# A change to a kernel

A Trainium2 kernel in raw Bass. Each change is traced through the code before it is run; then its result is given, and at the end why.

## The inputs

The reference program's inputs, by name, type and shape:

~~~text
x: float32 [32, 128, 512]
fside_16xSxS_0: float32 [16, 128, 128]
cond_64: float32 [32, 64]
mask_BxS_bk0: bool [32, 128]
mask_BxS_bf1: bool [32, 128]
L0_cond_g_in: float32 [512]
L0_cond_null_attn_bias: float32 [16]
L0_cond_Wq: float32 [512, 1024]
L0_cond_Wkv: float32 [512, 128]
L0_cond_Wo: float32 [1024, 512]
L0_cond_g_out: float32 [512]
L1_cond_g_norm: float32 [512]
L1_cond_Wq: float32 [512, 1024]
L1_cond_Wkv: float32 [512, 128]
L1_cond_q_scale: float32 [64]
L1_cond_k_scale: float32 [64]
L1_cond_null_attn_bias: float32 [16]
L1_cond_w0: float32 [1, 512]
L1_cond_b0: float32 [512]
L1_cond_g0: float32 [512]
L1_cond_w1: float32 [512, 512]
L1_cond_b1: float32 [512]
L1_cond_g1: float32 [512]
L1_cond_w2: float32 [512, 16]
L1_cond_b2: float32 [16]
L1_cond_Wout: float32 [1024, 512]
L1_cond_g_out: float32 [512]
~~~

## The kernel

This version passes the check below. Parts that the changes do not touch are left out, as marked.

~~~python
from contextlib import ExitStack
import concourse.bass as bass
from concourse import mybir
ALU = mybir.AluOpType
ACT = mybir.ActivationFunctionType
AX = mybir.AxisListType
F32 = mybir.dt.float32
F32R = mybir.dt.float32r
I32 = mybir.dt.int32
U8 = mybir.dt.uint8
P = 128
B = 32
D = 512
H = 16
DH = 64
INNER = H * DH
LAYERS = 2
N = LAYERS * B
KC = D // P
OC = INNER // P
QKV = INNER + 2 * DH
W = QKV + H
G = 4
HG = H // G
PARTS = [(0, 6), (6, 6), (12, 4)]
EPS = 1e-5
TINY = 1e-24
BIG = 1e38
LOWEST = -3.4e38
FIRST, LAST = 3, B - 4
def part_columns(p):
    first, count = PARTS[p]
    return first * DH, (W if p == len(PARTS) - 1 else (first + count) * DH)
def count(m, d=0):
    layer, b = m
    return b + (layer * B + 1 + d)
def wait(e, sem, m, d=0, by=1):
    value = count(m, d) * by
    if not (isinstance(value, int) and value <= 0):
        e.wait_ge(sem, value)
def wait_in_layer1(e, sem, m, d=0):
# ... lines 42 to 47 stand in the diff
    def straight(first, last):
        for n in range(first, last):
            if between:
                between(n)
            step(lambda d, n=n: ((n + d) // B, (n + d) % B) if 0 <= n + d < N else None)
    straight(-3, FIRST)
# ... lines 54 to 60 stand in the diff
    table = nc.dram_tensor("bias_table", (H, P, 2 * P), F32, kind="Internal").ap()
    x_of = [x, x_mid]
    out_of = [x_mid, out]
    with ExitStack() as ctx:
        def sb(name, shape, dt=F32):
            return ctx.enter_context(nc.sbuf_tensor(name, shape, dt))
        def psum(name):
            return ctx.enter_context(nc.psum_tensor(name, [P, 512], F32))
        def sem(name):
            return ctx.enter_context(nc.semaphore(name))
        def sems(name, n):
            return [sem(f"{name}{i}") for i in range(n)]
# ... lines 73 to 79 left out
        bias = sb("bias", [P, LAYERS, H, P])
        mask = sb("mask", [P, LAYERS, B, P], U8)
        g_in_sb = sb("g_in_sb", [P, LAYERS, KC])
        g_out_sb = sb("g_out_sb", [P, LAYERS, D])
# ... lines 84 to 93 left out
        minus_half = sb("minus_half", [P, 8])
        x_in = sb("x_in", [P, D])
        x_res = sb("x_res", [P, D])
        xn = sb("xn", [P, D])
        xt_h = sb("xt_h", [P, KC, P], F32R)
        xt_l = sb("xt_l", [P, KC, P], F32R)
        q_nat = sb("q_nat", [P, INNER])
# ... lines 101 to 114 stand in the diff
        null_s = sb("null_s", [P, H])
        nns_next = sb("nns_next", [P, H])
        nns = sb("nns", [P, H])
# ... lines 118 to 120 left out
        kt_l = sb("kt_l", [P, 2, P], F32R)
        v_h = sb("v_h", [P, 2 * P], F32R)
# ... lines 123 to 137 stand in the diff
        ot_h = sb("ot_h", [P, OC, P], F32R)
        ot_l = sb("ot_l", [P, OC, P], F32R)
        y_out = sb("y_out", [P, 2, D])
        y_t, x_out = y_out[:, 0, :], y_out[:, 1, :]
        w1_sb = sb("w1_sb", [P, KC, D])
        w2_sb = sb("w2_sb", [P, KC, H])
        b2_col = sb("b2_col", [H, 1])
        pos_i = sb("pos_i", [P, 1], I32)
# ... lines 146 to 155 stand in the diff
        bank_q = [psum("bank_q0"), psum("bank_q1")]
        bank_o = psum("bank_o")
        bank_t = psum("bank_t")
        bank_y = psum("bank_y")
# ... lines 160 to 177 left out
        wo_ready = sem("wo_ready")
        net_step = sem("net_step")
# ... lines 180 to 189 stand in the diff
        xt_ready = sem("xt_ready")
        q_psum = sems("q_psum", 3)
        q_copied = sem("q_copied")
        squares_ready = sems("squares_ready", 3)
        q_sum = sems("q_sum", 3)
        q_clamp = sems("q_clamp", 3)
        q_norm = sems("q_norm", 3)
        q_done = sems("q_done", 3)
        null_s_done = sem("null_s_done")
        nns_next_ready = sem("nns_next_ready")
        nns_ready = sem("nns_ready")
        qt_psum = sems("qt_psum", 2)
        qt_h_ready = sems("qt_h_ready", 2)
        qt_ready = sems("qt_ready", 2)
# ... lines 204 to 208 left out
        mask_ready = sem("mask_ready")
        bias_ready = sems("bias_ready", G)
# ... lines 211 to 219 stand in the diff
        pt_h_ready = sems("pt_h_ready", G)
        pt_ready = sems("pt_ready", G)
        pv_psum = sems("pv_psum", G)
# ... lines 223 to 232 stand in the diff
        SMALL_LOADS = 6 + 2 * LAYERS
        ROW_LOADS = 2 * LAYERS
# ... lines 235 to 240 left out
        def _(e):
# ... lines 242 to 260 left out
            for layer in range(LAYERS):
                e.dma_start(g_out_sb[:, layer, :], row(g_out[layer]).broadcast_to([P, D])).then_inc(rows_loaded, 16)
                m = (mask0, mask1)[layer].rearrange("(a b) s -> a b s", a=1)
                e.dma_start(mask[:, layer, :, :], m.broadcast_to([P, B, P])).then_inc(rows_loaded, 16)
# ... lines 265 to 273 stand in the diff
                if (m := at(3)) is not None:
                    wait(e, xn_ready, m, -1)
# ... lines 276 to 281 stand in the diff
                    load_wq(1)
                if n == 0:
                    e.wait_ge(wo_ready, 1)
                    load_wo(1)
                    e.wait_ge(net_step, TABLE)
                    e.dma_start(table, table_sb.unsqueeze(1).broadcast_to([H, P, 2 * P])).then_inc(table_stored, 16)
                if n == 1:
                    e.wait_ge(table_stored, 16)
                    shifted = bass.AP(table.tensor, P - 1, [[2 * P - 1, P], [2 * P * P, H], [1, P]])
# ... lines 291 to 293 left out
            e.wait_ge(x_stored, 16 * N)
        @block.gpsimd
        def _(e):
            e.memset(ident[:, :], 0.0).then_inc(consts_ready, 1)
            e.memset(minus_half[:, :], -0.5).then_inc(consts_ready, 1)
            e.iota(pos_i[:, :], pattern=[[0, 1]], base=P - 1, channel_multiplier=-1).then_inc(consts_ready, 1)
            e.wait_ge(consts_ready, 3)
            e.affine_select(out=ident[:, :], in_=ident[:, :], compare_op=ALU.not_equal, fill=1.0, base=0,
# ... lines 302 to 310 stand in the diff
            def masked_bias(m, g):
                if opens_layer(m) and g == 0:
# ... lines 313 to 318 left out
                wait(e, s_ready[(g + 2) % G], m, -1 if g < 2 else 0)
                e.tensor_tensor(bias_g[:, g % 2, :, :], bias[:, m[0], HG * g:HG * (g + 1), :],
                                mask_row[:, :].unsqueeze(1).broadcast_to([P, HG, P]), ALU.add)\
                    .then_inc(bias_ready[g], 1)
            def normalise(m, g):
# ... lines 324 to 365 stand in the diff
            def net_load(dst, src):
                e.dma_start(dst, src).then_inc(net_loaded, 16)
# ... lines 368 to 380 left out
            def net_copy(tp, copy):
                e.wait_ge(net_step, tp)
                e.activation(net_t, bank_t[:, :].rearrange("p (c t) -> p c t", c=KC), ACT.Copy).then_inc(net_step, 1)
            def project_weights(layer):
                e.wait_ge(wq_loaded, 16 * WQ_LOADS * (layer + 1))
                e.wait_ge(small_loaded, 16 * SMALL_LOADS)
                if layer:
                    e.wait_ge(q_psum[2], B)
                for c in range(KC):
                    e.activation(wq_h[:, c, 0:QKV], wq_raw[:, c, :], ACT.Copy, scale=g_in_sb[:, layer, c:c + 1])\
                        .then_inc(wq_h_ready, 1)
                e.wait_ge(null_ready, KC * (layer + 1))
                for c in range(KC):
                    e.activation(wq_h[:, c, QKV:W], w_null[:, c, :], ACT.Copy, scale=g_in_sb[:, layer, c:c + 1])\
                        .then_inc(wn_h_ready, 1)
            def output_weights(layer):
                e.wait_ge(wo_loaded, 16 * WO_LOADS * (layer + 1))
                if layer:
                    e.wait_ge(wo_half[1], B)
                for c in range(OC):
                    e.activation(wo_h[:, c, :], wo_raw[:, c, :], ACT.Copy).then_inc(wo_h_ready, 1)
            def split_xt(m):
                wait(e, xt_psum, m)
                wait(e, q_psum[2], m, -1)
                e.activation(xt_h[:, :, :], bank_t[:, :].rearrange("p (c t) -> p c t", c=KC), ACT.Copy)\
                    .then_inc(xt_h_ready, 1)
            def q_out(m, p):
                first, n = PARTS[p]
# ... lines 409 to 418 left out
            def split_qt(m, half):
                wait(e, qt_psum[half], m)
                wait(e, s_psum[2 * half + 1], m, -1)
                e.activation(qt_h[:, 4 * half:4 * half + 4, :], bank_t[:, :].rearrange("p (c t) -> p c t", c=4),
                             ACT.Copy).then_inc(qt_h_ready[half], 1)
            def split_kt(m):
                wait(e, kt_psum, m)
                wait(e, s_psum[3], m, -1)
                for half in range(2):
                    r = slice(half * DH, (half + 1) * DH)
                    last = e.activation(kt_h[r, half, :], bank_t[r, 0:P], ACT.Copy)
                last.then_inc(kt_h_ready, 1)
            def split_v(m):
                wait(e, q_done[2], m)
                wait(e, pv_psum[3], m, -1)
                v2 = v_h[:, 0:2 * P].rearrange("p (a b d) -> p a b d", a=2, b=2)
                for half in range(2):
# ... lines 436 to 449 stand in the diff
                e.activation(pt_h[:, g % 2, :, :], bank_p[:, :].rearrange("p (h i) -> p h i", h=HG), ACT.Copy)\
                    .then_inc(pt_h_ready[g], 1)
            def split_ot(m, half):
                wait(e, pv_psum[2 * half + 1], m)
                wait(e, wo_half[half], m, -1)
# ... lines 455 to 494 stand in the diff
                if n == B + 1:
                    output_weights(1)
            net_silu(GAIN1, EXP1)
            net_copy(TP1, TCOPY1)
            net_silu(GAIN2, EXP2)
            net_copy(TP2, TCOPY2)
            project_weights(0)
            output_weights(0)
            stream(e, step, between)
        @block.vector
# ... lines 505 to 510 stand in the diff
            e.wait_ge(small_loaded, 16 * SMALL_LOADS)
            e.tensor_scalar(null_kn[:, 0, :], null_k[:, :], DH ** -0.5, None, ALU.mult)
            e.tensor_tensor(nk_sq[:, :], null_k[:, :], null_k[:, :], ALU.mult).then_inc(nk_step, 1)
            e.scalar_tensor_tensor(out=k_mul[:, :], in0=k_mul[:, :], scalar=8.0, in1=qs[:, :], op0=ALU.mult,
                                   op1=ALU.mult).then_inc(nk_step, 1)
# ... lines 516 to 518 left out
            e.tensor_scalar(nk_ss[:, 0:1], nk_ss[:, 1:2], TINY, None, ALU.max).then_inc(nk_step, 1)
# ... lines 520 to 538 left out
            def project_weights(layer):
                if layer:
                    e.wait_ge(q_psum[2], B)
                for c in range(KC):
                    e.wait_ge(wq_h_ready, KC * layer + c + 1)
# ... lines 544 to 546 left out
                for c in range(KC):
                    e.wait_ge(wn_h_ready, KC * layer + c + 1)
                    last = e.scalar_tensor_tensor(out=wq_l[:, c, QKV:W], in0=w_null[:, c, :],
                                                  scalar=g_in_sb[:, layer, c:c + 1],
                                                  in1=wq_h[:, c, QKV:W].bitcast(F32),
                                                  op0=ALU.mult, op1=ALU.subtract)
                last.then_inc(wq_ready, 1)
            def output_weights(layer):
                for c in range(OC):
# ... lines 556 to 570 stand in the diff
                e.wait_ge(net_step, exp)
                e.tensor_scalar(net_e, net_e, 1.0, None, ALU.add).then_inc(net_step, 1)
                e.wait_ge(net_step, plus)
                e.reciprocal(net_e, net_e).then_inc(net_step, 1)
                e.wait_ge(net_step, rec)
                e.tensor_tensor(net, net, net_e, ALU.mult).then_inc(net_step, 1)
            def net_table():
# ... lines 578 to 580 left out
                e.wait_ge(net_step, POS)
                e.scalar_tensor_tensor(out=net, in0=w0_b, scalar=pos[:, :], in1=b0_b, op0=ALU.mult, op1=ALU.add)\
                    .then_inc(net_step, 1)
                net_norm(PRE1, ST1, MV1, VE1, RSTD1, CEN1, GAIN1, g_b[0])
                net_silu(EXP1, PLUS1, REC1, SILU1)
                e.wait_ge(net_step, MM1)
                e.tensor_tensor(net, bank_y[:, :], b1_b, ALU.add).then_inc(net_step, 1)
                net_norm(PRE2, ST2, MV2, VE2, RSTD2, CEN2, GAIN2, g_b[1])
                net_silu(EXP2, PLUS2, REC2, SILU2)
# ... lines 590 to 607 stand in the diff
                e.tensor_tensor(xt_l[:, :, :], bank_t[:, :].rearrange("p (c t) -> p c t", c=KC),
                                xt_h[:, :, :].bitcast(F32), ALU.subtract).then_inc(xt_ready, 1)
            def q_sums(m, p):
                if m[0] == 0:
                    return
                first, n = PARTS[p]
                n += p == 2
# ... lines 615 to 623 stand in the diff
                if m[0] == 1:
                    wait_in_layer1(e, q_norm[p], m)
                    wait(e, qt_psum[1], m, -1)
                    last = e.tensor_tensor(
# ... lines 628 to 630 left out
                    if p < 2:
                        last.then_inc(q_done[p], 1)
# ... lines 633 to 655 left out
            def split_qt(m, half):
                wait(e, qt_h_ready[half], m)
                e.tensor_tensor(qt_l[:, 4 * half:4 * half + 4, :], bank_t[:, :].rearrange("p (c t) -> p c t", c=4),
                                qt_h[:, 4 * half:4 * half + 4, :].bitcast(F32), ALU.subtract)\
                    .then_inc(qt_ready[half], 1)
            def split_kt(m):
                wait(e, kt_h_ready, m)
                for half in range(2):
                    r = slice(half * DH, (half + 1) * DH)
                    last = e.tensor_tensor(kt_l[r, half, :], bank_t[r, 0:P], kt_h[r, half, :].bitcast(F32), ALU.subtract)
                last.then_inc(kt_ready, 1)
            def split_v(m):
                wait(e, v_h_ready, m)
                h2 = v_h[:, :].rearrange("p (a b d) -> p a b d", a=2, b=2)
                l2 = v_l[:, :].rearrange("p (a b d) -> p a b d", a=2, b=2)
                for half in range(2):
                    last = e.tensor_tensor(l2[:, half, half, :], v_raw[:, :], h2[:, half, half, :].bitcast(F32),
                                           ALU.subtract)
                last.then_inc(v_ready, 1)
            def take_null_scores(m):
                wait(e, nns_next_ready, m)
                e.tensor_copy(nns[:, :], nns_next[:, :]).then_inc(nns_ready, 1)
            def take_mask(m):
                if opens_layer(m):
                    e.wait_ge(rows_loaded, 16 * ROW_LOADS)
                wait(e, bias_ready[3], m, -1)
                e.tensor_scalar(mask_row[:, :], mask[:, m[0], m[1], :], -1.0, BIG, ALU.add, ALU.mult)\
                    .then_inc(mask_ready, 1)
            def scores(m, g):
                hs = slice(HG * g, HG * (g + 1))
# ... lines 686 to 711 stand in the diff
                                pt_h[:, g % 2, :, :].bitcast(F32), ALU.subtract).then_inc(pt_ready[g], 1)
            def split_ot(m, half):
                cs = slice(4 * half, 4 * half + 4)
                wait(e, ot_h_ready[half], m)
# ... lines 716 to 795 stand in the diff
                if n == B - 1:
                    project_weights(1)
                if n == B + 1:
                    output_weights(1)
            net_table()
            null_columns(0, y_out[:, :, :].rearrange("p a n -> p (a n)"))
            project_weights(0)
            output_weights(0)
            stream(e, step, between)
        @block.tensor
        def _(e):
            e.wait_ge(consts_ready, 4)
            def product(out, passes):
                for k, (a, b) in enumerate(passes):
                    last = e.matmul(out, a, b, start=(k == 0), stop=(k == len(passes) - 1))
                return last
            def net_transposes(silu, tp):
                e.wait_ge(net_step, silu)
                for c in range(KC):
                    last = e.transpose(bank_t[:, c * P:(c + 1) * P], net[:, c * P:(c + 1) * P], ident[:, :])
# ... lines 816 to 822 left out
            def transpose_x(m):
                wait(e, xn_ready, m)
                if opens_layer(m) and m[0] == 0:
                    e.wait_ge(net_step, TABLE)
                else:
                    wait(e, kt_ready, m, -1)
                for c in range(KC):
                    last = e.transpose(bank_t[:, c * P:(c + 1) * P], xn[:, c * P:(c + 1) * P], ident[:, :])
                last.then_inc(xt_psum, 1)
# ... lines 832 to 859 left out
            def transpose_k(m):
                wait(e, qt_ready[1], m)
                e.transpose(bank_t[:, 0:P], k_nat[:, :, :].rearrange("p a d -> p (a d)"), ident[:, :])\
                    .then_inc(kt_psum, 1)
            def scores(m, g):
# ... lines 865 to 870 left out
                for j in range(2):
                    c = 2 * g + j
                    last = product(bank_s[g % 2][:, j * 2 * P:(j + 1) * 2 * P],
                                   [(qt_h[:, c, :], kh), (qt_h[:, c, :], kl), (qt_l[:, c, :], kh)])
                last.then_inc(s_psum[g], 1)
            def transpose_p(m, g):
                wait(e, p_ready[g], m)
                wait(e, pt_ready[(g + 3) % G], m, -1 if g == 0 else 0)
                for j in range(HG):
                    last = e.transpose(bank_p[:, j * P:(j + 1) * P], p_sb[:, g % 2, j, :], ident[:, :])
                last.then_inc(pt_psum[g], 1)
            def attend(m, g):
# ... lines 883 to 891 left out
                    passes += [(vh, ph), (vl, ph), (vh, pl)]
                o = bank_o[:, (g % 2) * 2 * P:(g % 2 + 1) * 2 * P].rearrange("p (c i) -> p c i", c=2)
                product(o, passes).then_inc(pv_psum[g], 1)
            def output(m, c0, c1):
                if opens_layer(m) and c0 == 0:
                    e.wait_ge(wo_ready, m[0] + 1)
                if c0 == 0:
                    wait(e, y_out_of_psum, m, -1)
                if c0 % 4 == 0:
                    wait(e, ot_ready[c0 // 4], m)
                for c in range(c0, c1):
                    for k, (a, b) in enumerate(((ot_h, wo_h), (ot_h, wo_l), (ot_l, wo_h))):
                        last = e.matmul(bank_y[:, :], a[:, c, :], b[:, c, :], start=(c == 0 and k == 0),
                                        stop=(c == OC - 1 and k == 2))
# ... lines 906 to 956 stand in the diff
        "L1_cond_g_norm", "L1_cond_Wq", "L1_cond_Wkv", "L1_cond_q_scale", "L1_cond_k_scale",
# ... lines 958 to 980 left out
~~~

## The check

Each version is built for the chip and then run in the instruction-level simulator with its race detector on. The run must end, and the outputs must be finite and agree with the reference within bounds. A version can fail by a data race, a semaphore race, a deadlock, NaN or inf, wrong values, a read of memory that it has not written, or a refusal by the build. The simulator fills memory that was never written with NaN and refuses most reads of bytes that still belong to an earlier tile. The race detector takes semaphore waits and drains, with what follows from them, as order. Queue order serves between TensorE's matmuls and transposes, except in the row-tile case below; on another engine it does not order a compute instruction's write after an earlier compute instruction's read, whatever the distance. It also counts as data races, when nothing orders them, two engines on one PSUM bank and 32-partition quadrant, reads included; two matmuls from different row tiles of one tiling mode into one bank and quadrant; and two Pool instructions in which different Q7 cores both read or both write the same 16 partitions, the cores being counted from each operand's start partition. A wait on an engine's compute instruction covers its earlier compute instructions. Most reads of SBUF or PSUM bytes last written under another tensor's name are refused, padding included.

## Change 1, to the kernel above

~~~diff
--- before.py
+++ after.py
@@ -42,6 +42,8 @@
     value = m[1] + (1 + d)
     if not (isinstance(value, int) and value <= 0):
         e.wait_ge(sem, value)
+def step_count(at):
+    return count(at(3)) if at(3) is not None else count(at(-1), 4)
 def opens_layer(m):
     return isinstance(m[1], int) and m[1] == 0
 def stream(e, step, between=None):
@@ -54,7 +56,7 @@
     for layer in range(LAYERS):
         with e.Fori(FIRST, LAST + 1) as i:
             step(lambda d: (layer, i + d))
-        straight(layer * B + LAST + 1, (layer + 1) * B + FIRST if layer + 1 < LAYERS else N + 2)
+        straight(layer * B + LAST + 1, (layer + 1) * B + FIRST if layer + 1 < LAYERS else N + 1)
 def build(nc, x, bias0, cond, mask0, mask1, g_in, null_bias, wq, wkv, wo, g_out, q_scale, k_scale,
           w0, b0, g0, w1, b1, g1, w2, b2, out):
     x_mid = nc.dram_tensor("x_mid", (B, P, D), F32, kind="Internal").ap()
@@ -101,14 +103,10 @@
         squares = sb("squares", [P, 6 * DH])
         k_nat = sb("k_nat", [P, 2, DH])
         v_raw = sb("v_raw", [P, DH])
-        ln_st = sb("ln_st", [P, 6])
-        ln_mv = sb("ln_mv", [P, 2])
-        ln_ve = sb("ln_ve", [P, 1])
-        ln_rstd = sb("ln_rstd", [P, 1])
-        y_st = sb("y_st", [P, 6])
-        y_mv = sb("y_mv", [P, 2])
-        y_ve = sb("y_ve", [P, 1])
-        y_rstd = sb("y_rstd", [P, 1])
+        moments = sb("moments", [P, 2, 6])
+        mean_var = sb("mean_var", [P, 2, 2])
+        var_eps = sb("var_eps", [P, 2])
+        rstd = sb("rstd", [P, 2])
         ss = sb("ss", [P, H + 1])
         ssc = sb("ssc", [P, H + 1])
         rnorm = sb("rnorm", [P, H + 1])
@@ -123,15 +121,12 @@
         v_l = sb("v_l", [P, 2 * P], F32R)
         mask_row = sb("mask_row", [P, P])
         bias_g = sb("bias_g", [P, 2, HG, P])
-        s_sb = sb("s_sb", [P, 2, HG, P])
+        s_sb = sb("s_sb", [P, 2, HG, P + 1])
         mx = sb("mx", [P, H])
         neg_m = sb("neg_m", [P, H])
-        d_null = sb("d_null", [P, H])
-        p_null = sb("p_null", [P, H])
         esum = sb("esum", [P, H])
-        den = sb("den", [P, H])
         rden = sb("rden", [P, H])
-        p_raw = sb("p_raw", [P, 2, HG, P])
+        p_raw = sb("p_raw", [P, 2, HG, P + 1])
         p_sb = sb("p_sb", [P, 2, HG, P])
         pt_h = sb("pt_h", [P, 2, HG, P], F32R)
         pt_l = sb("pt_l", [P, 2, HG, P], F32R)
@@ -146,10 +141,10 @@
         pos = sb("pos", [P, 1])
         table_sb = squares[0:H, 0:2 * P]
         flat = lambda t: t[:, :, :, :].rearrange("p a h j -> p a (h j)")
-        w0_b, b0_b = flat(p_raw)[:, 0, :], flat(p_raw)[:, 1, :]
+        w0_b, b0_b = flat(p_raw)[:, 0, 0:D], flat(p_raw)[:, 1, 0:D]
         g_b, b1_b = [flat(p_sb)[:, 0, :], flat(p_sb)[:, 1, :]], q_nat[:, 0:D]
-        net = flat(s_sb)[:, 0, :]
-        net_t = flat(s_sb)[:, 1, :].rearrange("p (c t) -> p c t", c=KC)
+        net = flat(s_sb)[:, 0, 0:D]
+        net_t = flat(s_sb)[:, 1, 0:D].rearrange("p (c t) -> p c t", c=KC)
         net_e = q_nat[:, D:2 * D]
         bank_s = [psum("bank_s0"), psum("bank_s1")]
         bank_p = psum("bank_p")
@@ -180,10 +175,11 @@
         x_loaded = sem("x_loaded")
         res_loaded = sem("res_loaded")
         x_stored = sem("x_stored")
-        ln_st_done = sem("ln_st_done")
-        ln_mv_done = sem("ln_mv_done")
-        ln_ve_done = sem("ln_ve_done")
-        ln_rstd_done = sem("ln_rstd_done")
+        x_moments = sem("x_moments")
+        y_moments = sem("y_moments")
+        mean_var_done = sem("mean_var_done")
+        var_eps_done = sem("var_eps_done")
+        rstd_done = sem("rstd_done")
         xn_ready = sem("xn_ready")
         xt_psum = sem("xt_psum")
         xt_h_ready = sem("xt_h_ready")
@@ -211,9 +207,7 @@
         s_psum = sems("s_psum", G)
         s_ready = sems("s_ready", G)
         neg_m_ready = sems("neg_m_ready", G)
-        d_null_ready = sems("d_null_ready", G)
         exp_ready = sems("exp_ready", G)
-        den_ready = sems("den_ready", G)
         rden_ready = sems("rden_ready", G)
         p_ready = sems("p_ready", G)
         pt_psum = sems("pt_psum", G)
@@ -223,10 +217,6 @@
         ot_h_ready = sems("ot_h_ready", 2)
         ot_ready = sems("ot_ready", 2)
         wo_half = sems("wo_half", 2)
-        y_st_done = sem("y_st_done")
-        y_mv_done = sem("y_mv_done")
-        y_ve_done = sem("y_ve_done")
-        y_rstd_done = sem("y_rstd_done")
         y_out_of_psum = sem("y_out_of_psum")
         x_out_ready = sem("x_out_ready")
         WQ_LOADS, WO_LOADS = 2, 1
@@ -265,9 +255,6 @@
             e.dma_start(bias[:, 0, :, :], bias0.rearrange("h i j -> i h j")).then_inc(bias0_loaded, 16)
             load_wo(0)
             def step(at):
-                if (m := at(-2)) is not None:
-                    wait(e, x_out_ready, m)
-                    e.dma_start(out_of[m[0]][m[1]], x_out).then_inc(x_stored, 16)
                 if (m := at(-1)) is not None:
                     wait(e, x_out_ready, m, -1)
                     e.dma_start(x_res[:, :], x_of[m[0]][m[1]]).then_inc(res_loaded, 16)
@@ -276,6 +263,9 @@
                     if m[0] == 1:
                         e.wait_ge(x_stored, (m[1] + 1) * 16)
                     e.dma_start(x_in[:, :], x_of[m[0]][m[1]]).then_inc(x_loaded, 16)
+                if (m := at(-1)) is not None:
+                    wait(e, x_out_ready, m)
+                    e.dma_start(out_of[m[0]][m[1]], x_out).then_inc(x_stored, 16)
             def between(n):
                 if n == -1:
                     e.wait_ge(wq_ready, 1)
@@ -302,9 +292,9 @@
                             pattern=[[-1, P]], channel_multiplier=1).then_inc(consts_ready, 1)
             e.wait_ge(nk_step, 4)
             e.tensor_tensor(nk_ss[:, 1:2], nk_ss[:, 0:1], minus_half[:, 0:1], ALU.pow).then_inc(nk_step, 1)
-            for ve, rstd in ((VE1, RSTD1), (VE2, RSTD2)):
+            for ve, done in ((VE1, RSTD1), (VE2, RSTD2)):
                 e.wait_ge(net_step, ve)
-                e.tensor_tensor(ln_rstd[:, :], ln_ve[:, :], minus_half[:, 0:1], ALU.pow).then_inc(net_step, 1)
+                e.tensor_tensor(rstd[:, 0:1], var_eps[:, 0:1], minus_half[:, 0:1], ALU.pow).then_inc(net_step, 1)
             e.wait_ge(bias0_loaded, 16)
             e.affine_select(out=bias[:, 0, :, :], in_=bias[:, 0, :, :], compare_op=ALU.is_ge, fill=-BIG, base=0,
                             pattern=[[0, H], [-1, P]], channel_multiplier=1).then_inc(causal_ready, 1)
@@ -324,42 +314,37 @@
                 wait(e, rden_ready[g], m)
                 wait(e, pt_psum[(g + 2) % G], m, -1 if g < 2 else 0)
                 r = rden[:, HG * g:HG * (g + 1)].unsqueeze(2).broadcast_to([P, HG, P])
-                e.tensor_tensor(p_sb[:, g % 2, :, :], p_raw[:, g % 2, :, :], r, ALU.mult).then_inc(p_ready[g], 1)
+                e.tensor_tensor(p_sb[:, g % 2, :, :], p_raw[:, g % 2, :, 0:P], r, ALU.mult).then_inc(p_ready[g], 1)
             def norms(m, p):
                 if m[0] == 0:
                     return
                 first, n = PARTS[p]
                 n += p == 2
+                wait_in_layer1(e, q_sum[p], m)
+                e.tensor_scalar(ssc[:, first:first + n], ss[:, first:first + n], TINY, None, ALU.max)\
+                    .then_inc(q_clamp[p], 1)
                 wait_in_layer1(e, q_clamp[p], m)
                 e.tensor_tensor(rnorm[:, first:first + n], ssc[:, first:first + n], minus_half[:, 0:n], ALU.pow)\
                     .then_inc(q_norm[p], 1)
+            def inverse_deviations(at):
+                e.wait_ge(var_eps_done, step_count(at))
+                e.tensor_tensor(rstd[:, :], var_eps[:, :], minus_half[:, 0:2], ALU.pow).then_inc(rstd_done, 1)
             def step(at):
-                m, after, prev, later = at(0), at(1), at(-1), at(2)
-                if prev is not None:
-                    normalise(prev, 3)
-                if m is not None:
-                    masked_bias(m, 1)
-                if later is not None:
-                    wait(e, ln_ve_done, later)
-                    e.tensor_tensor(ln_rstd[:, :], ln_ve[:, :], minus_half[:, 0:1], ALU.pow).then_inc(ln_rstd_done, 1)
-                if m is not None:
-                    normalise(m, 0)
-                if after is not None:
-                    norms(after, 0)
-                if m is not None:
-                    masked_bias(m, 2)
-                    normalise(m, 1)
-                if after is not None:
-                    norms(after, 1)
-                if m is not None:
-                    masked_bias(m, 3)
-                    normalise(m, 2)
-                if after is not None:
-                    norms(after, 2)
-                    masked_bias(after, 0)
-                if prev is not None:
-                    wait(e, y_ve_done, prev)
-                    e.tensor_tensor(y_rstd[:, :], y_ve[:, :], minus_half[:, 0:1], ALU.pow).then_inc(y_rstd_done, 1)
+                def on(d, stage, *which):
+                    if at(d) is not None:
+                        stage(at(d), *which)
+                on(0, masked_bias, 2)
+                on(0, masked_bias, 3)
+                on(0, normalise, 0)
+                on(1, masked_bias, 0)
+                on(1, norms, 0)
+                on(0, normalise, 1)
+                on(1, masked_bias, 1)
+                on(0, normalise, 2)
+                on(1, norms, 1)
+                inverse_deviations(at)
+                on(0, normalise, 3)
+                on(1, norms, 2)
             stream(e, step)
         @block.scalar
         def _(e):
@@ -436,14 +421,13 @@
                     last = e.activation(v2[:, half, half, :], v_raw[:, :], ACT.Copy)
                 last.then_inc(v_h_ready, 1)
             def exps(m, g):
-                wait(e, d_null_ready[g], m)
+                wait(e, neg_m_ready[g], m)
                 wait(e, p_ready[(g + 2) % G], m, -1 if g < 2 else 0)
                 for j in range(HG):
                     h = HG * g + j
-                    e.activation(p_raw[:, g % 2, j, :], s_sb[:, g % 2, j, :], ACT.Exp, bias=neg_m[:, h:h + 1],
-                                 accum_out=esum[:, h:h + 1])
-                e.activation(p_null[:, HG * g:HG * (g + 1)], d_null[:, HG * g:HG * (g + 1)], ACT.Exp)\
-                    .then_inc(exp_ready[g], 1)
+                    last = e.activation(p_raw[:, g % 2, j, :], s_sb[:, g % 2, j, :], ACT.Exp, bias=neg_m[:, h:h + 1],
+                                        accum_out=esum[:, h:h + 1])
+                last.then_inc(exp_ready[g], 1)
             def split_pt(m, g):
                 wait(e, pt_psum[g], m)
                 wait(e, pv_psum[(g + 2) % G], m, -1 if g < 2 else 0)
@@ -455,40 +439,27 @@
                 e.activation(ot_h[:, 4 * half:4 * half + 4, :], bank_o[:, :].rearrange("p (c t) -> p c t", c=4),
                              ACT.Identity, bias=null_v_col[:, :]).then_inc(ot_h_ready[half], 1)
             def step(at):
-                m, after, prev, later = at(0), at(1), at(-1), at(2)
-                if prev is not None:
-                    split_ot(prev, 0)
-                if m is not None:
-                    exps(m, 0)
-                if prev is not None:
-                    split_pt(prev, 3)
-                if after is not None:
-                    q_out(after, 0)
-                if m is not None:
-                    exps(m, 1)
-                    split_pt(m, 0)
-                if after is not None:
-                    q_out(after, 1)
-                if prev is not None:
-                    split_ot(prev, 1)
-                if m is not None:
-                    split_v(m)
-                    exps(m, 2)
-                if after is not None:
-                    q_out(after, 2)
-                if m is not None:
-                    split_pt(m, 1)
-                if after is not None:
-                    split_qt(after, 0)
-                if m is not None:
-                    exps(m, 3)
-                if after is not None:
-                    split_qt(after, 1)
-                    split_kt(after)
-                if m is not None:
-                    split_pt(m, 2)
-                if later is not None:
-                    split_xt(later)
+                def on(d, stage, *which):
+                    if at(d) is not None:
+                        stage(at(d), *which)
+                on(1, split_xt)
+                on(0, exps, 0)
+                on(0, exps, 1)
+                on(1, q_out, 0)
+                on(-1, split_ot, 1)
+                on(0, exps, 2)
+                on(1, q_out, 1)
+                on(0, split_v)
+                on(0, split_pt, 0)
+                on(0, exps, 3)
+                on(1, q_out, 2)
+                on(0, split_pt, 1)
+                on(1, split_qt, 0)
+                on(0, split_pt, 2)
+                on(0, split_ot, 0)
+                on(1, split_qt, 1)
+                on(0, split_pt, 3)
+                on(1, split_kt)
             def between(n):
                 if n == B - 1:
                     project_weights(1)
@@ -505,6 +476,7 @@
         def _(e):
             for t in (kt_h, kt_l):
                 e.memset(t[:, :, :].bitcast(F32), 0.0)
+            e.memset(mean_var[:, :, :], 0.0)
             e.memset(v_h[:, :].bitcast(F32), 0.0)
             e.memset(v_l[:, :].bitcast(F32), 0.0).then_inc(zeros_ready, 1)
             e.wait_ge(zeros_ready, 1)
@@ -556,15 +528,16 @@
                     e.wait_ge(wo_h_ready, OC * layer + c + 1)
                     last = e.tensor_tensor(wo_l[:, c, :], wo_raw[:, c, :], wo_h[:, c, :].bitcast(F32), ALU.subtract)
                 last.then_inc(wo_ready, 1)
-            def net_norm(pre, st, mv, ve, rstd, cen, gain, g):
+            def net_norm(pre, st, mv, ve, rstd_step, cen, gain, g):
                 e.wait_ge(net_step, pre)
-                e.bn_stats(ln_st[:, :], net).then_inc(net_step, 1)
+                e.bn_stats(moments[:, 0, :], net).then_inc(net_step, 1)
                 e.wait_ge(net_step, st)
-                e.bn_aggr(ln_mv[:, :], ln_st[:, :]).then_inc(net_step, 1)
+                e.bn_aggr(mean_var[:, 0, :], moments[:, 0, :]).then_inc(net_step, 1)
                 e.wait_ge(net_step, mv)
-                e.tensor_scalar(ln_ve[:, :], ln_mv[:, 1:2], EPS, None, ALU.add).then_inc(net_step, 1)
-                e.wait_ge(net_step, rstd)
-                e.tensor_scalar(net, net, ln_mv[:, 0:1], ln_rstd[:, :], ALU.subtract, ALU.mult).then_inc(net_step, 1)
+                e.tensor_scalar(var_eps[:, 0:1], mean_var[:, 0, 1:2], EPS, None, ALU.add).then_inc(net_step, 1)
+                e.wait_ge(net_step, rstd_step)
+                e.tensor_scalar(net, net, mean_var[:, 0, 0:1], rstd[:, 0:1], ALU.subtract, ALU.mult)\
+                    .then_inc(net_step, 1)
                 e.wait_ge(net_step, cen)
                 e.tensor_tensor(net, net, g, ALU.mult).then_inc(net_step, 1)
             def net_silu(exp, plus, rec, silu):
@@ -590,18 +563,26 @@
                 e.wait_ge(net_step, MM2)
                 e.memset(table_sb[:, P:2 * P], -BIG)
                 e.tensor_scalar(table_sb[:, 0:P], bank_y[0:H, 0:P], b2_col[:, :], None, ALU.add).then_inc(net_step, 1)
-            def ln_stats(m):
+            def x_stats(m):
                 wait(e, x_loaded, m, by=16)
-                e.bn_stats(ln_st[:, :], x_in[:, :]).then_inc(ln_st_done, 1)
-                wait(e, ln_st_done, m)
-                e.nop(nofuse=True)
-                e.bn_aggr(ln_mv[:, :], ln_st[:, :]).then_inc(ln_mv_done, 1)
-                wait(e, ln_mv_done, m)
-                e.tensor_scalar(ln_ve[:, :], ln_mv[:, 1:2], EPS, None, ALU.add).then_inc(ln_ve_done, 1)
+                e.bn_stats(moments[:, 0, :], x_in[:, :]).then_inc(x_moments, 1)
+            def y_stats(m):
+                wait(e, wo_half[1], m)
+                e.bn_stats(moments[:, 1, :], bank_y[:, :]).then_inc(y_moments, 1)
+            def means_variances(at):
+                last = None
+                for i, (d, stats) in enumerate(((3, x_moments), (-1, y_moments))):
+                    if at(d) is not None:
+                        wait(e, stats, at(d))
+                        e.nop(nofuse=True)
+                        last = e.bn_aggr(mean_var[:, i, :], moments[:, i, :])
+                last.then_inc(mean_var_done, 1)
+                e.wait_ge(mean_var_done, step_count(at))
+                e.tensor_scalar(var_eps[:, :], mean_var[:, :, 1], EPS, None, ALU.add).then_inc(var_eps_done, 1)
             def ln_apply(m):
-                wait(e, ln_rstd_done, m)
+                wait(e, rstd_done, m)
                 wait(e, xt_psum, m, -1)
-                e.tensor_scalar(xn[:, :], x_in[:, :], ln_mv[:, 0:1], ln_rstd[:, :], ALU.subtract, ALU.mult)\
+                e.tensor_scalar(xn[:, :], x_in[:, :], mean_var[:, 0, 0:1], rstd[:, 0:1], ALU.subtract, ALU.mult)\
                     .then_inc(xn_ready, 1)
             def split_xt(m):
                 wait(e, xt_h_ready, m)
@@ -615,9 +596,6 @@
                 wait_in_layer1(e, squares_ready[p], m)
                 e.reduce_sum(ss[:, first:first + n], squares[:, 0:n * DH].rearrange("p (h d) -> p h d", h=n), AX.X)\
                     .then_inc(q_sum[p], 1)
-                wait_in_layer1(e, q_sum[p], m)
-                e.tensor_scalar(ssc[:, first:first + n], ss[:, first:first + n], TINY, None, ALU.max)\
-                    .then_inc(q_clamp[p], 1)
             def q_scale_out(m, p):
                 first, n = PARTS[p]
                 bank = bank_q[p % 2]
@@ -686,26 +664,22 @@
                 wait(e, s_psum[g], m)
                 wait(e, bias_ready[g], m)
                 wait(e, exp_ready[(g + 2) % G], m, -1 if g < 2 else 0)
-                e.nop(nofuse=True)
+                if g == 0:
+                    wait(e, nns_ready, m)
+                e.tensor_scalar(s_sb[:, g % 2, :, P], nns[:, hs], -1.0, None, ALU.mult)
                 for j in range(HG):
                     h = HG * g + j
-                    last = e.tensor_tensor_reduce(s_sb[:, g % 2, j, :], bank_s[g % 2][:, j * P:(j + 1) * P],
+                    last = e.tensor_tensor_reduce(s_sb[:, g % 2, j, 0:P], bank_s[g % 2][:, j * P:(j + 1) * P],
                                                   bias_g[:, g % 2, j, :], 1.0, LOWEST, ALU.add, ALU.max,
                                                   mx[:, h:h + 1])
                 last.then_inc(s_ready[g], 1)
                 wait(e, s_ready[g], m)
-                if g == 0:
-                    wait(e, nns_ready, m)
                 e.scalar_tensor_tensor(out=neg_m[:, hs], in0=mx[:, hs], scalar=-1.0, in1=nns[:, hs],
                                        op0=ALU.mult, op1=ALU.min).then_inc(neg_m_ready[g], 1)
-                wait(e, neg_m_ready[g], m)
-                e.tensor_tensor(d_null[:, hs], neg_m[:, hs], nns[:, hs], ALU.subtract).then_inc(d_null_ready[g], 1)
             def sums(m, g):
                 hs = slice(HG * g, HG * (g + 1))
                 wait(e, exp_ready[g], m)
-                e.tensor_tensor(den[:, hs], esum[:, hs], p_null[:, hs], ALU.add).then_inc(den_ready[g], 1)
-                wait(e, den_ready[g], m)
-                e.reciprocal(rden[:, hs], den[:, hs]).then_inc(rden_ready[g], 1)
+                e.reciprocal(rden[:, hs], esum[:, hs]).then_inc(rden_ready[g], 1)
             def split_pt(m, g):
                 wait(e, pt_h_ready[g], m)
                 e.tensor_tensor(pt_l[:, g % 2, :, :], bank_p[:, :].rearrange("p (h i) -> p h i", h=HG),
@@ -716,80 +690,54 @@
                 e.scalar_tensor_tensor(out=ot_l[:, cs, :], in0=bank_o[:, :].rearrange("p (c t) -> p c t", c=4),
                                        scalar=null_v_col[:, :], in1=ot_h[:, cs, :].bitcast(F32),
                                        op0=ALU.add, op1=ALU.subtract).then_inc(ot_ready[half], 1)
-            def y_stats(m):
-                wait(e, wo_half[1], m)
-                e.bn_stats(y_st[:, :], bank_y[:, :]).then_inc(y_st_done, 1)
-                wait(e, y_st_done, m)
-                e.nop(nofuse=True)
-                e.bn_aggr(y_mv[:, :], y_st[:, :]).then_inc(y_mv_done, 1)
-                wait(e, y_mv_done, m)
-                e.tensor_scalar(y_ve[:, :], y_mv[:, 1:2], EPS, None, ALU.add).then_inc(y_ve_done, 1)
-                e.scalar_tensor_tensor(out=y_t, in0=bank_y[:, :], scalar=y_mv[:, 0:1], in1=g_out_sb[:, m[0], :],
+            def y_center(m):
+                wait(e, mean_var_done, m, 4)
+                e.scalar_tensor_tensor(out=y_t, in0=bank_y[:, :], scalar=mean_var[:, 1, 0:1], in1=g_out_sb[:, m[0], :],
                                        op0=ALU.subtract, op1=ALU.mult).then_inc(y_out_of_psum, 1)
             def y_finish(m):
-                wait(e, y_rstd_done, m)
+                wait(e, rstd_done, m, 4)
                 wait(e, y_out_of_psum, m)
                 wait(e, res_loaded, m, by=16)
                 wait(e, x_stored, m, -1, by=16)
-                e.scalar_tensor_tensor(out=x_out, in0=y_t, scalar=y_rstd[:, :], in1=x_res[:, :],
+                e.scalar_tensor_tensor(out=x_out, in0=y_t, scalar=rstd[:, 1:2], in1=x_res[:, :],
                                        op0=ALU.mult, op1=ALU.add).then_inc(x_out_ready, 1)
             def step(at):
-                m, after, prev, done, later = at(0), at(1), at(-1), at(-2), at(2)
-                if m is not None:
-                    take_null_scores(m)
-                if prev is not None:
-                    sums(prev, 3)
-                if m is not None:
-                    scores(m, 0)
-                if prev is not None:
-                    split_ot(prev, 0)
-                if later is not None:
-                    ln_stats(later)
-                if done is not None:
-                    y_finish(done)
-                if m is not None:
-                    sums(m, 0)
-                if prev is not None:
-                    split_pt(prev, 3)
-                if after is not None:
-                    q_sums(after, 0)
-                if m is not None:
-                    scores(m, 1)
-                if later is not None:
-                    ln_apply(later)
-                if after is not None:
-                    q_scale_out(after, 0)
-                if m is not None:
-                    sums(m, 1)
-                    split_pt(m, 0)
-                if after is not None:
-                    q_sums(after, 1)
-                if prev is not None:
-                    split_ot(prev, 1)
-                if m is not None:
-                    split_v(m)
-                    scores(m, 2)
-                if after is not None:
-                    q_scale_out(after, 1)
-                if m is not None:
-                    sums(m, 2)
-                    split_pt(m, 1)
-                if after is not None:
-                    split_qt(after, 0)
-                    q_sums(after, 2)
-                if m is not None:
-                    scores(m, 3)
-                if after is not None:
-                    q_scale_out(after, 2)
-                    split_qt(after, 1)
-                    take_mask(after)
-                    split_kt(after)
-                if m is not None:
-                    split_pt(m, 2)
-                if later is not None:
-                    split_xt(later)
-                if prev is not None:
-                    y_stats(prev)
+                def on(d, stage, *which):
+                    if at(d) is not None:
+                        stage(at(d), *which)
+                on(0, scores, 0)
+                on(1, split_xt)
+                on(2, ln_apply)
+                on(0, scores, 1)
+                on(0, sums, 0)
+                on(0, scores, 2)
+                on(1, take_mask)
+                on(3, x_stats)
+                on(1, q_sums, 0)
+                on(-1, split_ot, 1)
+                on(0, sums, 1)
+                on(0, scores, 3)
+                on(1, q_sums, 1)
+                on(1, q_scale_out, 0)
+                on(0, sums, 2)
+                on(0, split_v)
+                on(0, split_pt, 0)
+                on(-1, y_stats)
+                means_variances(at)
+                on(-1, y_center)
+                on(0, sums, 3)
+                on(1, q_scale_out, 1)
+                on(1, q_sums, 2)
+                on(0, split_pt, 1)
+                on(-1, y_finish)
+                on(1, split_qt, 0)
+                on(1, q_scale_out, 2)
+                on(0, split_pt, 2)
+                on(0, split_ot, 0)
+                on(1, split_qt, 1)
+                on(0, split_pt, 3)
+                on(1, take_null_scores)
+                on(1, split_kt)
             def between(n):
                 if n == B - 2:
                     null_columns(1, w1_sb[:, 0:2, :].rearrange("p c n -> p (c n)"))
@@ -906,51 +854,32 @@
                 if c1 % 4 == 0:
                     last.then_inc(wo_half[c1 // 4 - 1], 1)
             def step(at):
-                m, after, prev, later = at(0), at(1), at(-1), at(2)
-                if m is not None:
-                    scores(m, 0)
-                if after is not None:
-                    project(after, 0)
-                if prev is not None:
-                    transpose_p(prev, 3)
-                    attend(prev, 2)
-                if m is not None:
-                    scores(m, 1)
-                if prev is not None:
-                    output(prev, 0, 2)
-                if m is not None:
-                    transpose_p(m, 0)
-                if after is not None:
-                    project(after, 1)
-                if prev is not None:
-                    attend(prev, 3)
-                if m is not None:
-                    scores(m, 2)
-                if after is not None:
-                    project(after, 2)
-                if m is not None:
-                    transpose_p(m, 1)
-                if after is not None:
-                    transpose_q(after, 0)
-                if prev is not None:
-                    output(prev, 2, 4)
-                if m is not None:
-                    attend(m, 0)
-                    scores(m, 3)
-                if after is not None:
-                    transpose_q(after, 1)
-                if prev is not None:
-                    output(prev, 4, 6)
-                if after is not None:
-                    transpose_k(after)
-                if m is not None:
-                    transpose_p(m, 2)
-                if prev is not None:
-                    output(prev, 6, 8)
-                if later is not None:
-                    transpose_x(later)
-                if m is not None:
-                    attend(m, 1)
+                def on(d, stage, *which):
+                    if at(d) is not None:
+                        stage(at(d), *which)
+                on(0, scores, 0)
+                on(1, transpose_x)
+                on(0, scores, 1)
+                on(-1, attend, 2)
+                on(0, scores, 2)
+                on(1, project, 0)
+                on(-1, attend, 3)
+                on(1, project, 1)
+                on(0, scores, 3)
+                on(-1, output, 4, 6)
+                on(0, transpose_p, 0)
+                on(-1, output, 6, 8)
+                on(1, project, 2)
+                on(0, transpose_p, 1)
+                on(0, attend, 0)
+                on(1, transpose_q, 0)
+                on(0, transpose_p, 2)
+                on(0, attend, 1)
+                on(1, transpose_q, 1)
+                on(0, transpose_p, 3)
+                on(0, output, 0, 2)
+                on(1, transpose_k)
+                on(0, output, 2, 4)
             stream(e, step)
 _INS = ["x", "fside_16xSxS_0", "cond_64", "mask_BxS_bk0", "mask_BxS_bf1",
         "L0_cond_g_in", "L0_cond_null_attn_bias", "L0_cond_Wq", "L0_cond_Wkv", "L0_cond_Wo", "L0_cond_g_out",
~~~

### Trace

**Step 1. Hunks in order.**
- `step_count` is new; the last straight run ends at `N + 1`, not `N + 2`.
- `ln_*`/`y_*` statistics merge into `moments`, `mean_var`, `var_eps`, `rstd`; `d_null`, `p_null`, `den` go.
- `s_sb` and `p_raw` rows grow to P + 1; the net views are cut to `0:D`.
- Semaphores: 16 removed (`ln_*`, `y_*`, `d_null_ready`, `den_ready`), 5 added.
- Sync: the store moves from `at(-2)` to `at(-1)`, after the loads.
- Pool: `norms` takes over the clamp, `inverse_deviations` is added, the stages are reordered.
- Scalar: `exps` includes the null column; reordered; `between` kept.
- Vector: `mean_var` memset, merged statistics, `scores` writes column P, `nop` dropped, reordered; `between` kept.
- TensorE: reordered; `output(m, 0, 2)` and `output(m, 2, 4)` move from `at(-1)` to `at(0)`.

**Step 2. Step counts.** In step n, `count(at(3))` is n + 4 and `count(at(-1), 4)` is (n - 1) + 1 + 4 = n + 4. First trip n = -3 gives 1; a middle trip n = 10 gives 14; the last, n = 64, gives 68. `mean_var_done`, `var_eps_done` and `rstd_done` rise once per step, because every step has `at(3)` or `at(-1)`. The two branches agree. With the store now at `at(-1)`, n = 64 = N stores batch 63, so the shorter range is enough.

**Step 3. Statistics buffers.** Is `mean_var[:, 1, :]` read before a write at n = -3? `e.memset(mean_var[:, :, :], 0.0)` precedes the memset that raises `zeros_ready`, which is awaited; the pow input is EPS, finite.

Can `bn_aggr` overwrite `mean_var[:, 0, :]` while `ln_apply` reads it? The x load waits for `xn_ready`, `x_stats` waits for that load, and `bn_aggr` waits for `x_moments`, so that order holds. At n = 61, where `at(3)` is gone, only row 1 is rewritten. Pool's `rstd` write waits for `var_eps_done`, a Vector instruction after `ln_apply`. The next `var_eps` write follows `y_finish` or `ln_apply`, both waiting for the previous step's `rstd_done`.

**Step 4. Null column.** `s_sb[..., P]` holds -nns; Exp with bias `neg_m` gives exp(neg_m - nns), the old `p_null`, and `accum_out` adds it. Scalar's wait for `neg_m_ready[g]` covers the earlier column write. Overwriting s_sb waits for `exp_ready[(g + 2) % G]`. `take_null_scores(n + 1)` overwrites `nns` after `sums(n, 3)`, whose `exp_ready[3]` depends on the last `neg_m` read. What `exps` writes to column P of `p_raw` is never read, since `normalise` takes `0:P`.

**Step 5. Clamp on Pool.** Could `ssc` or `ss` be overwritten early? Pool waits for `q_sum[p]`, a Vector instruction after the previous `q_scale_out(p)`, which waited for `q_norm[p]`. Thus the previous pow has ended. Clamp to pow has the `q_clamp` wait.

**Step 6. Space and views.** `s_sb` and `p_raw` each gain 32 bytes per partition, against 192 bytes lost with `d_null`, `p_null` and `den`. `flat(s_sb)[:, 0, 0:D]` takes 512 of 516 contiguous elements. Legal.

**Step 7. Steady-state order.** In step n TensorE runs scores 0, transpose_x, scores 1, and so on to `output(m, 0, 2)`, `transpose_k(n + 1)`, `output(m, 2, 4)`. `output(m, 0, 2)` needs `ot_ready[0]` of m, from `split_ot(0, 0)` in the same step, and `y_out_of_psum` of m - 1, from `y_center` earlier in the same Vector step. Neither needs a later TensorE instruction. Pool's `masked_bias(n, 3)` needs `s_ready[1]`; Vector's `take_mask(n + 1)` comes after scores 2, so its wait for `bias_ready[3]` is met. The steady state moves on the printed waits; the waits inside `project`, `transpose_q`, `attend` and `q_out` are left out.

**Step 8. The layer boundary, weights for q.** `straight` calls `between(n)` before `step(n)`; steps 29 to 34 are straight. `project_weights(1)` comes before step 31 and waits for `q_psum[2]` at 32, met by `project(31, 2)` in step 30. `project((1, 0), 0)` is in step 31, after it. That fits.

**Step 9. The layer boundary, output weights.** The same question for `wo`: does `output((1, 0), 0, 2)` still follow `output_weights(1)`? The waiting line is
`if opens_layer(m) and c0 == 0: e.wait_ge(wo_ready, m[0] + 1)`,
so `wo_ready` must be 2. Its only printed increments are Vector's `last.then_inc(wo_ready, 1)`, once per `output_weights`: the first before the stream, the second in `between` under `if n == B + 1`, that is before step 33.

The old code called `output(prev, 0, 2)`, reaching (1, 0) in step 33, after that call. The new `on(0, output, 0, 2)` reaches (1, 0) in step n = 32. `opens_layer` is true there: step 32 is straight and m = (1, 0) holds integers.

**Step 10. Can Vector get out of step 32?** Vector's step 32 ends with `on(1, split_kt)` for (1, 1). It waits for `kt_h_ready` at count 34. Scalar's `split_kt` gives that after `wait(e, kt_psum, m)` at 34. The increment comes from `transpose_k((1, 1))` on TensorE, called in step 32 directly after `on(0, output, 0, 2)`.

Hence TensorE waits for `wo_ready >= 2` before `transpose_k`; Scalar waits for `kt_psum` 34 at the end of step 32; Vector waits for `kt_h_ready` 34 and cannot reach `between(33)`, the only place that raises `wo_ready` to 2. Scalar cannot reach its own `output_weights(1)` either, whose `wo_h_ready` Vector would need.

Could TensorE go past the wait? The Trainium skill's TensorE page lets the queue pull LDWEIGHTS ahead, while matmuls stay in program order; `transpose_k` is a matmul behind the blocked one. No other engine raises `kt_psum`. The cycle closes on every schedule.

**Step 11. Remaining places.** `output_weights(1)` also waits for `wo_half[1]` at 32, met in step 32 by `output((0, 31), 6, 8)`; that wait is not the obstacle. Sync waits for `x_out_ready` of (0, 31), which `y_finish` in step 32 gives. `output((0, 0), 0, 2)` needs `wo_ready` 1, raised before the stream, so layer 0 runs through.

**Step 12. Weighing.** The data hazards examined close on printed waits. The moved first half of `output` meets a load point left at B + 1, one step too late. The forecast is a hang in step 32, with TensorE, Scalar and Vector in a cycle over `wo_ready`, `kt_psum` and `kt_h_ready`; a race in the omitted lines is only possible, this is certain.

Verdict before the run: it deadlocks (chance of passing: 3 in 100).

### Result

The version deadlocked.

~~~text
DeadlockException: Deadlock detected!
simulate(): machine quiescent with 17 timeline(s) still parked — deadlock:
  core 0 I-1286: parked on SemWait { wait: SyncWait { sync_type: semaphore, id: 160, ant_name: Some("kt_psum"), wait_mode: sem_ge_imm, wait_value: Some(34), wait_reg: None }, receive_overhead_ns: 4 }
  core 0 I-153: parked on SemWait { wait: SyncWait { sync_type: semaphore, id: 128, ant_name: Some("xn_ready"), wait_mode: sem_ge_imm, wait_value: Some(36), wait_reg: None }, receive_overhead_ns: 0 }
  core 0 I-2780: parked on SemWait { wait: SyncWait { sync_type: semaphore, id: 161, ant_name: Some("kt_h_ready"), wait_mode: sem_ge_imm, wait_value: Some(34), wait_reg: None }, receive_overhead_ns: 7 }
  core 0 I-467: parked on SemWait { wait: SyncWait { sync_type: semaphore, id: 174, ant_name: Some("s_ready0"), wait_mode: sem_ge_imm, wait_value: Some(34), wait_reg: None }, receive_overhead_ns: 35 }
[cut]
~~~

## Trying a fix

Steps 9 and 10 of the trace found it: Scalar parked on `kt_psum` 34 and Vector on `kt_h_ready` 34 are their step 32 waits. A repair must let `transpose_k` precede the `wo_ready` wait; loading before step 32 would instead block on `wo_half[1]` 32.

~~~diff
--- before.py
+++ after.py
@@ -878,6 +878,6 @@
                 on(1, transpose_q, 1)
                 on(0, transpose_p, 3)
+                on(1, transpose_k)
                 on(0, output, 0, 2)
-                on(1, transpose_k)
                 on(0, output, 2, 4)
             stream(e, step)
~~~

With `transpose_k` first, Scalar and Vector finish step 32, and `output_weights(1)` finds `wo_half[1]` at 32 and raises `wo_ready` to 2, which frees TensorE. The swapped stages use different banks, `bank_t` and `bank_y`, and each keeps its waits; no count or space changes. The remaining risk is a second fault hidden behind the hang, likely in layer 1 or in left-out waits of the reordered stages. Chance of passing: 77 in 100.

The patched version passed the check.

The run confirms that Scalar and Vector get through step 32 once `transpose_k` stands before the `wo_ready` wait, and that the check finds no second fault; the patched version was not run on a chip. The patch cures the fault and adds no wait. In every step that has both stages, `output(m, 0, 2)` now stands behind the wait for `qt_ready[1]`; the moved calls of `output` stay in `at(0)`. The word "must" in the try is too strict: by the printed code, `output_weights(1)` could instead run inside step 32, on Scalar and Vector directly before `split_kt`, because `output((0, 31), 6, 8)` stands ahead of the `wo_ready` wait; that repair was not run.

## Why change 1 failed

A wait can never end when its increment comes only after something that stands behind the wait in the same queue. The code decides this: `transpose_k` stood behind TensorE's wait, and Vector's way to `between(33)` led through that transpose.

Before the change, `output(prev, 0, 2)` met (1, 0) in step 33, and the step 32 `transpose_k` did not stand behind it.

A chip would hang too: the Trainium skill's page on debugging hangs lists unsatisfiable semaphore waits.

The trace in hindsight. The forecast of a hang was right, and steps 9 and 10 decided it. Step 12 calls the load point "one step too late", but the patched version leaves it at `B + 1` and passes: it was late only for what stood behind the wait.

Step 7 left open the waits in `project`, `transpose_q`, `attend` and `q_out`, and step 12 a possible race in omitted lines. The first run stopped at the deadlock and could not settle them for the whole stream; the patched version ran to its end and raised none.

Step 11 rightly says that the `wo_half[1]` wait is met in step 32, which is also why the whole call could not simply move one step earlier.

To carry over. When a pipeline stage moves to an earlier step, recheck every one-off preparation that it waits for: nothing that the preparing engines need in order to reach or finish it may stand behind the wait for it, and nothing that its own waits need may stand behind it in the preparing engines' queues.
